# A change to a kernel

A Trainium2 kernel in raw Bass. Each change is traced through the code before it is run; then its result is given, and at the end why.

## The inputs

From the reference program:

~~~python
kernel_name = 'mk_cond_resid_d4_seqx_r4_4f458f'
~~~

The reference program's inputs, by name, type and shape:

~~~text
x: float32 [2, 1024, 256]
condB_zX: float32 [2]
condB_zY: float32 [2]
condB_zR: float32 [2]
itok_B_0_2: int32 [2]
itok_B_0_15: int32 [2]
fside_Bx8_0: float32 [2, 8]
condB_sharedgateprob: float32 [2]
L1_cond_W1: float32 [256, 64]
L1_cond_b1: float32 [64]
L1_cond_v: float32 [64]
L2_cond_fc1_w: float32 [1024, 256]
L2_cond_fc1_b: float32 [1024]
L2_cond_fc2_w: float32 [192, 1024]
L2_cond_fc2_b: float32 [192]
L2_cond_experts_w: float32 [16, 64, 1024]
L2_cond_experts_b: float32 [16, 64]
L3_cond_Wg: float32 [8, 256, 1024]
L3_cond_Wu: float32 [8, 256, 1024]
L3_cond_Wd: float32 [8, 1024, 256]
L3_cond_Sg: float32 [256, 1024]
L3_cond_Su: float32 [256, 1024]
L3_cond_Sd: float32 [1024, 256]
~~~

## The kernel

This version passes the check below. Parts that the changes do not touch are left out, as marked.

~~~python
import math
import concourse.bass as bass
from concourse import mybir
from contextlib import ExitStack
def stencil_attention_experts(nc, x_rows, x_sides, scalars, types, expert_ids, w1, b1, v, fc1_w, fc1_b, fc2_w, fc2_b,
                              experts_w, experts_b, moe_w, out):
    f32 = mybir.dt.float32
    f32r = mybir.dt.float32r
    i32 = mybir.dt.int32
    ALU = mybir.AluOpType
    ACT = mybir.ActivationFunctionType
    AX = mybir.AxisListType.X
    P = 128
    D, B, S = x_rows.shape
    DC = D // P
    T = B * S
    TB = 512
    NT = T // TB
    NTB = S // TB
# ... lines 20 to 22 left out
    KC = S // P
    E = moe_w.shape[0]
    EG = E - 1
    UP = DC * F
    SHARED = fc2_w.shape[3]
    NEG = -1e30
    PAIR = 2
    RING = 4
    GROUP = 32
# ... lines 32 to 38 stand in the diff
            return ctx.enter_context(nc.sbuf_tensor(name, shape, dt))
        def sem(name):
            return ctx.enter_context(nc.semaphore(name))
        xT = sb("xT", [P, DC, T])
        sc_in = sb("sc_in", [P, scalars.shape[0]])
        ids = sb("ids", [1, B], i32)
        c0 = sb("c0", [P, B])
# ... lines 46 to 81 left out
        x_nb = early("x_nb", [P, DC, S])
        x_up = early("x_up", [P, B, DC, S])
        x_dn = early("x_dn", [P, B, DC, S])
        poly = early("poly", [P, B, DC, S])
        outer_t = place("outer_t", top[0] - 16 * KB, [P, B, DC, S], f32r)[:, :, 1, :]
        ident = early("ident", [P, P])
        beside = early("beside", [P, DC, P])
        beside_zx = early("beside_zx", [P, DC, P])
# ... lines 90 to 123 left out
        ctx_parts = place("ctx_parts", FREE, [P, B, D], f32r)
        x_tok = x_up[:, :, :, :].rearrange("p b c (h s) -> p b (c h) s", s=D)
        HALF = TB // 2
        attn = x_dn[:, 0, 0, 0:TB].rearrange("p (h s) -> p h s", h=NTB)
# ... lines 128 to 134 left out
        probs_t = poly[:, :, 0, :].rearrange("p b (k l) -> p b k l", l=P)
# ... lines 136 to 151 left out
        silu0 = place("silu0", FCH + 12 * KB, [P, 2, TB])
        silu1 = place("silu1", FCH + 16 * KB, [P, TB])
        hidden0 = place("hidden0", FCH + 18 * KB, [P, TB])
        p5_copy = place("p5_copy", FREE, [P, TB])
        u_sum = place("u_sum", FREE + 2 * KB, [P, TB])
        hidden1 = place("hidden1", FREE + 4 * KB, [P, TB])
        ps = ctx.enter_context(nc.psum_tensor("ps", [P, 8, TB], f32))
# ... lines 159 to 165 stand in the diff
        SUMS = slice(KC, KC + KC * KC)
        EX, F_OUT, F_IN = (slice(0, KC * KC), slice(KC * KC, KC * KC + KC), slice(KC * KC + KC, KC * KC + 2 * KC))
        beside_done = sem("beside_done")
        beside_scaled = sem("beside_scaled")
        near_seeded = sem("near_seeded")
        banks_set = sem("banks_set")
        own_scaled = sem("own_scaled")
# ... lines 173 to 179 left out
        types_done = sem("types_done")
        masks_done = sem("masks_done")
        near_ps = sem("near_ps")
        scal_in = sem("scal_in")
        types_in = sem("types_in")
        ids_in = sem("ids_in")
        w1_in = sem("w1_in")
# ... lines 187 to 192 stand in the diff
        tokens_summed = sem("tokens_summed")
        fc1_in = [sem(f"fc1_in{c}") for c in range(DC)]
        fc_in = sem("fc_in")
        piece_in = [sem(f"piece_in{q}") for q in range(RAWS)]
        dve_step = sem("dve_step")
        coef_done = sem("coef_done")
        pool_step = sem("pool_step")
        poly_done = sem("poly_done")
        v_done = sem("v_done")
        x1_done = sem("x1_done")
# ... lines 203 to 266 left out
        h1_ready = sem("h1_ready")
        down0_done = sem("down0_done")
        down1_done = sem("down1_done")
        acc_read = sem("acc_read")
        last_down = sem("last_down")
        last_scaled = sem("last_scaled")
        last_added = sem("last_added")
# ... lines 274 to 279 stand in the diff
        ROUNDS = 2
        GROUPS = ROUNDS * FC
        def earlier(e, i, by):
            return (e, i - by) if i >= by else (e - 1, i - by + GROUPS)
        def starts(e, i, n):
            return isinstance(e, int) and e * GROUPS + i < n
        def fc2_cols(tile):
# ... lines 287 to 293 left out
        def _(sp):
            def x_load(b, h):
                s0, s1 = ((0, CUTS[0][1] + 8), (CUTS[0][1] + 8, S))[h]
                sp.dma_start(xT[:, :, b * S + s0:b * S + s1],
                             x_rows[:, b, s0:s1].rearrange("(c p) s -> p c s", p=P)).then_inc(x_in[b][h], 16)
            def neighbours_load():
                sp.dma_start(x_up[:, 1, :, :], x_sides[0, :, :].rearrange("(c p) s -> p c s", p=P)) \
                  .then_inc(rows_in, 16)
                sp.wait_ge(x1_done, NTB)
                sp.dma_start(x_nb[:, :, 1:S - 1], x_rows[:, 1, 0:S - 2].rearrange("(c p) s -> p c s", p=P)) \
# ... lines 304 to 310 stand in the diff
                sp.dma_start(b1_sb[side, :], b1.unsqueeze(1)).then_inc(w1_in, 16)
                sp.dma_start(v_sb[side, :], v.unsqueeze(1)).then_inc(w1_in, 16)
            fc1_load(0)
            fc1_load(1)
            sp.dma_start(raw[:, UP:UP + FC2], fc2_w.rearrange("p c k m -> p (c k m)")).then_inc(fc_in, 16)
            def expert_load(b, tile, done, bias_done):
                eid = sp.value_load(ids[0:1, b:b + 1], min_val=0, max_val=experts_w.shape[0] - 1)
                sp.dma_start(tile, experts_w[ds(eid, 1), :, :, :, :].rearrange("e p c k m -> (e p) (c k m)")) \
                  .then_inc(done, 16)
                sp.dma_start(out_bias[SHARED:P, b, :],
                             experts_b[ds(eid, 1), :].rearrange("e (m c) -> (e m) c", c=DC)).then_inc(bias_done, 16)
            sp.wait_ge(ids_in, 16)
            expert_load(0, raw[:, UP + FC2:FCW], fc_in, bias_in)
            x_load(1, 0)
            x_load(1, 1)
            neighbours_load()
            expert_load(1, raw_1[:, :, :].rearrange("p n m -> p (n m)"), fc_in_1, bias_in_1)
            def piece_load(e, k):
                src = moe_w[e, k, :, :] if isinstance(e, int) else \
                    moe_w[ds(e, 1), k, :, :].rearrange("e p w -> (e p) w")
                sp.dma_start(piece[:, k % RAWS, 0:S1, :], src.rearrange("p (t m) -> p t m", m=P)) \
                  .then_inc(piece_in[k % RAWS], 16)
            sp.wait_ge(fc_split, FCW // LOW)
            for k in range(FC):
                if k >= RAWS:
                    sp.wait_ge(wlo_done, k - RAWS + 1)
                piece_load(0, k)
            with sp.Fori(1, E) as e:
                for k in range(FC):
                    sp.wait_ge(wlo_done, e * FC + k - RAWS + 1)
# ... lines 341 to 343 left out
            for n, (r, h, c) in enumerate(order):
                t = 2 * r + h
                if n == len(order) - 1:
                    sp.wait_ge(last_added, 1)
                else:
                    sp.wait_ge(acc_read, (E - 1) * ROUNDS * 4 + n + 1)
                sp.dma_start(out.rearrange("(c p) t -> p c t", p=P)[:, c, t * TB:(t + 1) * TB],
                             xT[:, c, t * TB:(t + 1) * TB]).then_inc(stored, 16)
            sp.wait_ge(stored, 16 * NT * DC)
        @block.gpsimd
        def _(pool):
# ... lines 355 to 378 left out
            for part in range(PARTS):
                fill_where(spots[:, part], ALU.not_equal, (1.0, -1.0, -1.0)[part], [[-GROUP, TILES], [-1, KC]], 1,
                           -KC * part).then_inc(spots_done, 1)
            nc.gpsimd.iota(counts[0], [[P, KC]], base=1, channel_multiplier=1, allow_small_or_imprecise_dtypes=True)
            nc.gpsimd.iota(counts[1], [[-P, KC]], base=S, channel_multiplier=-1, allow_small_or_imprecise_dtypes=True)
            nc.gpsimd.memset(counts[2], float(S - 1)).then_inc(consts_done, 1)
            pool_steps = [6]
            def link(ins):
                pool_steps[0] += 1
                ins.then_inc(pool_step, 1)
                pool.wait_ge(pool_step, pool_steps[0])
            pool.wait_ge(types_in, 16)
            link(nc.gpsimd.tensor_copy(type_f[:, :], type_i[:, :]))
            for i in range(2):
                link(nc.gpsimd.tensor_scalar(sel[:, i, :], type_f[:, :], float(i), None, ALU.is_equal))
            link(nc.gpsimd.tensor_scalar(place_f[:, :], sel[:, 0, :], -2.0, 2.0, ALU.mult, ALU.add))
            link(nc.gpsimd.tensor_tensor(place_f[:, :], place_f[:, :], sel[:, 1, :], ALU.subtract))
            nc.gpsimd.tensor_copy(type_place[:, :], place_f[:, :]).then_inc(types_done, 1)
            pool.wait_ge(w1_in, 80)
            nc.gpsimd.tensor_tensor(v_wide[:, :], ones[:, :], v_sb[:, 0:1].to_broadcast([2 * A, P]),
                                    ALU.mult).then_inc(v_done, 1)
            pool.wait_ge(rows_in, 16)
            pool.dma_start(x_up[:, 1, :, :], x_sides[1, :, :].rearrange("(c p) s -> p c s", p=P),
                           accum_op=ALU.add).then_inc(rows_summed, 16)
            pool.wait_ge(tokens_in, 16)
            pool.dma_start(x_nb[:, :, 1:S - 1], x_rows[:, 1, 2:S].rearrange("(c p) s -> p c s", p=P),
                           accum_op=ALU.add).then_inc(tokens_summed, 16)
            pool.wait_ge(last_scaled, 1)
            xs = xT[:, DC - 1, (NT - 1) * TB:NT * TB]
            nc.gpsimd.tensor_tensor(xs, xs, p5_copy[:, :], ALU.add).then_inc(last_added, 1)
        @block.scalar
        def _(act):
            act.dma_start(sc_in[:, :], scalars.partition_broadcast(P)).then_inc(scal_in, 16)
            act.dma_start(type_i[:, :], types.partition_broadcast(P)).then_inc(types_in, 16)
            act.dma_start(ids[:, :], expert_ids.unsqueeze(0)).then_inc(ids_in, 16)
            def stencil_poly(b, h):
                s0, s1 = CUTS[h]
                act.wait_ge(x_in[b][h], 16)
                nc.scalar.activation(poly[:, b, :, s0:s1], xT[:, :, b * S + s0:b * S + s1], ACT.Identity,
                                     bias=c0[:, b:b + 1], scale=neg_zr[:, b:b + 1]).then_inc(poly_done, 1)
            def mask_source(b):
                act.wait_ge(types_done, 1)
                act.wait_ge(consts_done, 1)
# ... lines 422 to 435 stand in the diff
                                     bias=b1_sb[:, 0:1]).then_inc(attn_done, 1)
            def score_layers():
                act.wait_ge(attn_ps, 2 * NTB)
                nc.scalar.activation(attn_1, ps[:, 4, :], ACT.Tanh, bias=b1_sb[:, 0:1]).then_inc(attn_done, 1)
            def tokens_out(b, r):
                act.wait_ge(tok_ps, 2 * b + r + 1)
                if b > 0:
                    act.wait_ge(x1_done, NTB * (b + 1))
                nc.scalar.activation(x_tok[:, b, r * KC // 2:(r + 1) * KC // 2, :].rearrange("p k d -> p (k d)"),
                                     ps[:, TOK_BANK[b][r]:TOK_BANK[b][r] + 2, :].rearrange("p n t -> p (n t)"),
                                     ACT.Copy).then_inc(tok_done, 1)
# ... lines 447 to 453 left out
            def inner_exps(h):
                act.wait_ge(probs_asked, h + 1)
                part = probs[:, 1, h * KC // NTB:(h + 1) * KC // NTB]
                nc.scalar.activation(part, part, ACT.Exp).then_inc(probs_done, 1)
# ... lines 458 to 465 left out
            def context_out(b):
                act.wait_ge(ctx_ps, b + 1)
                nc.scalar.activation(ctx_parts[:, b, :], ps[:, CTX_BANK[b], 0:D], ACT.Copy).then_inc(ctx_hi_done, 1)
            def own_scaling():
                act.wait_ge(own_recip_done, 1)
                for k in range(KC // NTB, KC):
                    last = nc.scalar.activation(probs[:, 0, k, :], probs[:, 0, k, :], ACT.Copy,
                                                scale=own_recip[:, k:k + 1])
                last.then_inc(own_scaled, 1)
            def transposed_out(b, h):
                act.wait_ge(probst_ps, NTB * b + h + 1)
                nc.scalar.activation(probs_t[:, b, h * KC // NTB:(h + 1) * KC // NTB, :].rearrange("p k l -> p (k l)"),
                                     ps[:, 4 * b + h, :], ACT.Copy).then_inc(probst_done, 1)
            def fc_weights(first, last):
                for i in range(first, last):
                    nc.scalar.activation(fcw_hi[:, i * FCP:(i + 1) * FCP], raw[:, i * FCP:(i + 1) * FCP],
                                         ACT.Copy).then_inc(fc_hi_split, 1)
            def down_weights():
                nc.scalar.activation(fc2_cols(fcw_hi)[:, :, 0:SHARED], raw_2, ACT.Copy).then_inc(fc_hi_split, 1)
                nc.scalar.activation(fc2_cols(fcw_hi)[:, :, SHARED:P], raw_0, ACT.Copy).then_inc(fc_hi_split, 1)
            def x2_high(tb):
                for c in range(DC):
                    act.wait_ge(x2_summed, DC * tb + c + 1)
                    nc.scalar.activation(x2_hi[:, tb, c, :], xT[:, c, tb * TB:(tb + 1) * TB],
                                         ACT.Copy).then_inc(x2_hi_done, 1)
            def piece_high(e, k, after_round=True):
# ... lines 492 to 495 left out
                nc.scalar.activation(w_hi[k][:, :, :], piece[:, k % RAWS, A11:RT, :], ACT.Copy).then_inc(whi_done, 1)
            def tokens_high(p, i):
                if i < T4:
# ... lines 499 to 501 left out
                    src = xT[:, c, tb * TB:(tb + 1) * TB]
# ... lines 503 to 505 left out
                nc.scalar.activation(xc_hi[p][i][:, :], src, ACT.Copy).then_inc(xhi_done, 1)
            act.wait_ge(beside_done, 1)
            nc.scalar.activation(table_probe[:, :], ident[0:A, 0:1], ACT.Tanh)
            act.wait_ge(scal_in, 16)
            act.wait_ge(beside_done, 1 + DC)
            nc.scalar.activation(beside_zx[:, :, :], beside[:, :, :], ACT.Copy, scale=sc_in[:, ZX:ZX + 1]) \
# ... lines 512 to 529 stand in the diff
            score_layer(1)
            chunk_exponentials(1, 4)
            tokens_out(0, 0)
            chunk_exponentials(4, KC)
            outer_exps(0)
            factor_exps()
            tokens_out(0, 1)
# ... lines 537 to 566 left out
            def expert_high(h):
                act.wait_ge(fc_in_1, 16)
                act.wait_ge(down_done, RING + FC + (h + 1) * FC // 2)
                nc.scalar.activation(expert_cols(fcw_hi, h), raw_cols(h), ACT.Copy).then_inc(part_hi_done, 1)
            act.wait_ge(bias_in, 16 * (2 + B))
            for tb in range(NT):
                for k in range(FC):
# ... lines 574 to 580 left out
                    nc.scalar.activation(h_hi[:, k % RING, :], stage[:, n % PAIR, :], ACT.Copy).then_inc(fc_hi_done, 1)
                    for stage_of_1 in between.get((tb, k), []):
                        stage_of_1()
                    if (tb, k) == (NTB, 0):
                        act.wait_ge(pooled_ps, NT * DC)
            def seed(e, i):
# ... lines 587 to 590 left out
                nc.scalar.activation(ps[:, BANK_B + i % 2, :], ps[:, BANK_A, :], ACT.Copy).then_inc(seeded, 1)
            def p5_out(e, i):
# ... lines 593 to 596 left out
                nc.scalar.activation(p5_copy[:, :], ps[:, BANK_E, :], ACT.Copy).then_inc(p5_copied, 1)
# ... lines 598 to 609 left out
            def hidden0_high(e, i):
# ... lines 611 to 614 left out
                nc.scalar.activation(h0_hi[:, i % 2, :], hidden0[:, :], ACT.Copy).then_inc(h0_hi_done, 1)
            def hidden1_high(e, i):
# ... lines 617 to 620 left out
                nc.scalar.activation(h1_hi[:, :], hidden1[:, :], ACT.Copy).then_inc(h1_hi_done, 1)
# ... lines 622 to 651 left out
            nc.scalar.activation(p5_copy[:, :], ps[:, ACC + 2 * DC - 1, :], ACT.Copy,
                                 scale=gate[:, E - 1, NT - 1:NT]).then_inc(last_scaled, 1)
        @block.vector
        def _(dve):
            steps = [0]
            def link(ins):
                steps[0] += 1
                ins.then_inc(dve_step, 1)
                dve.wait_ge(dve_step, steps[0])
# ... lines 661 to 665 left out
            nc.vector.memset(ctx_parts[:, :, :].bitcast(f32), 0.0).then_inc(cleared, 1)
# ... lines 667 to 672 left out
            link(nc.vector.tensor_tensor(c0[:, :], sc_in[:, ZX:ZX + B], sc_in[:, ZY:ZY + B], ALU.add))
            link(nc.vector.tensor_scalar(c0[:, :], c0[:, :], -2.0, 1.0, ALU.mult, ALU.add))
            link(nc.vector.tensor_tensor(c0[:, :], c0[:, :], sc_in[:, ZR:ZR + B], ALU.add))
            nc.vector.tensor_scalar(neg_zr[:, :], sc_in[:, ZR:ZR + B], -1.0, None, ALU.mult).then_inc(coef_done, 1)
            def cut(b, h):
                return (h * TB, (h + 1) * TB) if b == 0 else CUTS[h]
            def gates():
                link(nc.vector.tensor_scalar(one_less_sg[:, :], sc_in[:, SG:SG + B], -1.0, 1.0, ALU.mult, ALU.add))
                for b in range(B):
                    blocks = slice(b * NTB, (b + 1) * NTB)
                    link(nc.vector.tensor_scalar(gate[:, 0:EG, blocks],
                                                 wide(sc_in[:, GP + b * EG:GP + (b + 1) * EG], 2, [P, EG, NTB]),
                                                 one_less_sg[:, b:b + 1], None, ALU.mult))
                    link(nc.vector.tensor_copy(gate[:, EG, blocks], sc_in[:, SG + b:SG + b + 1].to_broadcast([P, NTB])))
# ... lines 687 to 707 stand in the diff
                part = poly[:, b, :, s0:s1]
# ... lines 709 to 721 stand in the diff
                    nc.vector.tensor_tensor(fcw_lo[:, i * LOW:(i + 1) * LOW], raw[:, i * LOW:(i + 1) * LOW],
                                            fcw_hi[:, i * LOW:(i + 1) * LOW].bitcast(f32),
                                            ALU.subtract).then_inc(fc_split, 1)
            def down_low(h):
                def part(tile, columns):
                    ks = slice(h * FC // 2, (h + 1) * FC // 2)
                    return tile.rearrange("p (c k) m -> p c k m", c=DC)[:, :, ks, columns]
                for i, columns in enumerate((slice(0, SHARED), slice(SHARED, P))):
                    dve.wait_ge(fc_hi_split, DC + i + 1)
                    nc.vector.tensor_tensor(part(fc2_cols(fcw_lo), columns), part((raw_2, raw_0)[i], slice(None)),
                                            part(fc2_cols(fcw_hi), columns).bitcast(f32),
                                            ALU.subtract).then_inc(fc_split, 1)
            def expert_low(h):
# ... lines 735 to 750 stand in the diff
            def flag_of(b):
                return blend[:, b, P:P + KC * KC].rearrange("p (k c) -> p k c", c=KC)
            def half(h):
                return slice(h * KC // NTB, (h + 1) * KC // NTB)
            def scores_of(b, h):
                if b == 0:
                    first = SCORE_BANKS[h][0]
# ... lines 758 to 761 left out
            def masked_scores(b, h):
                dve.wait_ge(masks_done, b + 1)
                dve.wait_ge(scores_ps, NTB * b + h + 1)
                link(nc.vector.tensor_tensor(pairs(probs[:, b, half(h)]), scores_of(b, h),
                                             mask_of(b).unsqueeze(1).unsqueeze(1).to_broadcast([P, KC // 4, 2, P]),
                                             ALU.add))
            def own_chunk_maxima(h):
                dve.wait_ge(masks_done, 1)
                dve.wait_ge(scores_ps, h + 1)
                for k in range(h * KC // NTB, (h + 1) * KC // NTB):
                    j, i = divmod(k % (KC // NTB), 2)
                    nc.vector.tensor_tensor_reduce(probs[:, 0, k, :], ps[:, SCORE_BANKS[h][i], j * P:(j + 1) * P],
                                                   mask_of(0), -1.0, -2 * NEG, ALU.add, ALU.min,
                                                   neg_inner[:, k:k + 1]).then_inc(chunks_asked, 1)
            def chunk_maxima(b, h):
                dve.wait_ge(scores_ps, NTB * b + h + 1)
# ... lines 778 to 780 left out
            def inner_maxima(b, h):
                link(nc.vector.tensor_reduce(inner_max[:, b, half(h)], probs[:, b, half(h)], AX, ALU.max))
# ... lines 783 to 785 left out
            def outer_maxima(b):
                dve.wait_ge(maxima_done, NTB * (b + 1))
                link(nc.vector.tensor_tensor(flagged[:, b], flag_of(b), wide(chunk_max[:, b, :], 1, KK), ALU.add))
                link(nc.vector.tensor_reduce(outer_max[:, b, :], flagged[:, b], AX, ALU.max))
            def row_maxima(b):
                outer_maxima(b)
                link(nc.vector.tensor_tensor(row_max[:, b, :], inner_max[:, b, :], outer_max[:, b, :], ALU.max))
            def factors():
                dve.wait_ge(chunks_asked, KC)
                link(nc.vector.tensor_tensor(apart[:, :], neg_inner[:, :], outer_max[:, 0, :], ALU.add))
                nc.vector.tensor_scalar(exp_in[:, 0, F_OUT], apart[:, :], 0.0, None, ALU.min) \
                  .then_inc(factors_asked, 1)
                nc.vector.tensor_scalar(exp_in[:, 0, F_IN], apart[:, :], -1.0, 0.0, ALU.mult, ALU.min) \
                  .then_inc(factors_asked, 1)
            def diagonal(h):
                part = x_nb[:, h, 0:TB].rearrange("p (k l) -> p k l", l=P)
                link(nc.vector.tensor_tensor(part, ps[:, 4 + h, :].rearrange("p (k l) -> p k l", l=P),
                                             wide(ident[:, :], 1, [P, KC // NTB, P]), ALU.mult))
                link(nc.vector.tensor_reduce(col[:, half(h)], part, AX, ALU.add))
            def outer_exponents(b):
                if b == 0:
                    dve.wait_ge(cols_ps, NTB)
# ... lines 808 to 811 left out
                link(nc.vector.tensor_tensor(ex.rearrange("p (m i) k -> p m i k", i=2),
                                             flag_of(b).rearrange("p k (m i) -> p m i k", i=2),
                                             wide(by_token, 3, [P, KC // 2, 2, KC]), ALU.add))
# ... lines 815 to 817 left out
                else:
                    link(less)
                    nc.vector.tensor_tensor(exp_in[:, b, F_OUT], outer_max[:, b, :], row_max[:, b, :],
                                            ALU.subtract).then_inc(exps_asked, 1)
            def inner_exponents(b, h):
                nc.vector.tensor_tensor(probs[:, b, half(h)], probs[:, b, half(h)],
                                        wide(row_max[:, b, half(h)], 2, [P, KC // NTB, P]),
                                        ALU.subtract).then_inc(probs_asked, 1)
            def inner_sums(b, h):
                dve.wait_ge(probs_done, h + 1)
                link(nc.vector.tensor_reduce(denom[:, b, half(h)], probs[:, b, half(h)], AX, ALU.add))
            def outer_denominators(b):
# ... lines 830 to 832 left out
                nc.vector.tensor_reduce(outer_sum[:, b, :], ps[:, SUM_BANK[b], SUMS].rearrange("p (c k) -> p k c", k=KC),
                                        AX, ALU.add).then_inc(outer_read, 1)
                dve.wait_ge(outer_read, b + 1)
                link(nc.vector.tensor_tensor(outer_sum[:, b, :], outer_sum[:, b, :],
                                             out_counted[:, :] if b == 0 else exp_out[:, b, F_OUT], ALU.mult))
            def own_sums_scaled():
                counts = blend[:, 0, P + KC * KC:]
                dve.wait_ge(chunk_exps, KC)
                link(nc.vector.tensor_tensor(denom[:, 0, :], denom[:, 0, :], counts, ALU.mult))
                dve.wait_ge(factors_done, 1)
                link(nc.vector.tensor_tensor(denom[:, 0, :], denom[:, 0, :], exp_out[:, 0, F_IN], ALU.mult))
                link(nc.vector.tensor_tensor(out_counted[:, :], exp_out[:, 0, F_OUT], counts, ALU.mult))
            def denominators(b):
                link(nc.vector.tensor_tensor(denom[:, b, :], denom[:, b, :], outer_sum[:, b, :], ALU.add))
                if b > 0:
                    link(nc.vector.tensor_tensor(denom[:, b, :], denom[:, b, :], blend[:, b, P + KC * KC:], ALU.mult))
                link(nc.vector.reciprocal(recip[:, b, :], denom[:, b, :]))
                if b == 0:
                    nc.vector.tensor_tensor(own_recip[:, :], recip[:, b, :], exp_out[:, b, F_IN], ALU.mult) \
                      .then_inc(own_recip_done, 1)
                    dve.wait_ge(own_recip_done, 1)
            def own_scaling(b, h):
                scale = own_recip[:, half(h)] if b == 0 else recip[:, b, half(h)]
                nc.vector.tensor_tensor(probs[:, b, half(h)], probs[:, b, half(h)],
                                        wide(scale, 2, [P, KC // NTB, P]), ALU.mult) \
                  .then_inc(probs_scaled, 1)
            def outer_scaling(b):
                shape = [P, TILES, PARTS, KC]
                nc.vector.tensor_tensor(outer_w[:, b, :].rearrange("p (j g k) -> p j g k", j=TILES, k=KC)[:, :, 0:PARTS, :],
                                        exp_out[:, b, F_OUT].unsqueeze(1).unsqueeze(1).to_broadcast(shape),
                                        recip[:, b, :].unsqueeze(1).unsqueeze(1).to_broadcast(shape), ALU.mult) \
                  .then_inc(outer_scaled, 1)
            def part_masks():
                dve.wait_ge(spots_done, PARTS)
                nc.vector.tensor_reduce(own_chunk[:, :], spots[:, :, :, :].rearrange("p g j k -> p k (g j)"), AX,
                                        ALU.add).then_inc(masked_parts, 1)
                nc.vector.tensor_reduce(low_part[:, :], spots[:, 1:PARTS].rearrange("p g j k -> p g (j k)"), AX,
                                        ALU.add, negate=True).then_inc(masked_parts, 1)
            def ctx_low(b):
                dve.wait_ge(ctx_hi_done, b + 1)
                dve.wait_ge(masked_parts, 2)
                nc.vector.scalar_tensor_tensor(ctx_parts[:, b, :], ps[:, CTX_BANK[b], 0:D], low_part[:, 1:2],
                                               ctx_parts[:, b, :].bitcast(f32), ALU.mult,
                                               ALU.subtract).then_inc(ctx_done, 1)
            def outer_rows_split(b):
# ... lines 878 to 880 left out
                link(nc.vector.scalar_tensor_tensor(outer_rows[:, b, :], ps[:, 4 * b + 2, 0:P], low_part[:, 0:1],
                                                    outer_rows[:, b, :].bitcast(f32), ALU.mult, ALU.subtract))
            def outer_spread(b, h):
                shape = [P, KC // NTB, P]
                nc.vector.tensor_tensor(outer_t[:, b, h * TB:(h + 1) * TB]
                                        .rearrange("p (k l) -> p k l", l=P),
                                        wide(outer_rows[:, b, :].bitcast(f32), 1, shape),
                                        wide(own_chunk[:, half(h)], 2, shape), ALU.mult).then_inc(outert_done, 1)
            def pooled_added(tb):
                b, h = tb // NTB, tb % NTB
                for c in range(DC):
                    dve.wait_ge(pooled_ps, DC * tb + c + 1)
                    xs = xT[:, c, tb * TB:(tb + 1) * TB]
                    nc.vector.tensor_tensor(xs, xs, ps[:, 4 * b + 2 * c + h, :], ALU.add).then_inc(x2_summed, 1)
            def x2_low(tb):
                for c in range(DC):
                    dve.wait_ge(x2_hi_done, DC * tb + c + 1)
                    nc.vector.tensor_tensor(x2_lo[:, tb, c, :], xT[:, c, tb * TB:(tb + 1) * TB],
                                            x2_hi[:, tb, c, :].bitcast(f32), ALU.subtract).then_inc(x2_done, 1)
            def piece_sums(e, k):
# ... lines 901 to 903 left out
                nc.vector.tensor_tensor(w[S1], w[A21], w[A22], ALU.add).then_inc(wsum_done, 1)
# ... lines 905 to 913 left out
            def token_block(p, h, c):
                return xT[:, c, (2 * p + h) * TB:(2 * p + h + 1) * TB]
# ... lines 916 to 923 left out
                    dve.wait_ge(xsum_done, 4 * p + 1)
                    nc.vector.tensor_tensor(t2, b22, t1, ALU.subtract).then_inc(xsum_done, 1)
                    dve.wait_ge(xsum_done, 4 * p + 3)
                    nc.vector.tensor_tensor(t4, b21, t2, ALU.subtract).then_inc(xsum_done, 1)
            def tokens_low(p, i):
                dve.wait_ge(xhi_done, XT * p + i + 1)
# ... lines 930 to 941 stand in the diff
            own_chunk_maxima(1)
            chunk_maxima(0, 1)
            outer_maxima(0)
            outer_exponents(0)
            factors()
            own_sums_scaled()
# ... lines 948 to 956 left out
            pooled_added(0)
            x2_low(0)
            pooled_added(1)
            down_low(0)
            up_low(2, 3)
            between = {(0, 0): [lambda: up_low(3, 4), lambda: stencil_square(1, 0)],
# ... lines 963 to 970 stand in the diff
                       (1, 0): [lambda: diagonal(1), lambda: row_maxima(1)],
                       (1, 1): [lambda: outer_exponents(1), lambda: inner_exponents(1, 0),
                                lambda: inner_exponents(1, 1)],
                       (1, 2): [lambda: gates(), lambda: inner_sums(1, 0), lambda: inner_sums(1, 1)],
                       (1, 4): [lambda: outer_denominators(1), lambda: denominators(1), lambda: outer_scaling(1),
                                lambda: own_scaling(1, 0)],
# ... lines 977 to 998 left out
            def gate1_seed(e, i):
# ... lines 1000 to 1002 left out
                nc.vector.tensor_tensor(ps[:, BANK_E, :], ps[:, BANK_B + i % 2, :], p5_copy[:, :],
                                        ALU.add).then_inc(g1_seeded, 1)
            for tb in range(NT):
                b = tb // NTB
                for k in range(FC):
# ... lines 1008 to 1013 left out
                    for part in ahead.get((tb, k), []):
                        part()
# ... lines 1016 to 1018 left out
                if tb == NTB:
                    dve.wait_ge(bias_in_1, 16)
                for c in range(DC):
                    xs = xT[:, c, tb * TB:(tb + 1) * TB]
                    nc.vector.scalar_tensor_tensor(xs, ps[:, FC_OUT + c, :], out_bias[:, b, c:c + 1], xs,
                                                   ALU.add, ALU.add).then_inc(fc_summed, 1)
# ... lines 1025 to 1029 left out
            def hidden0_mul(e, i):
# ... lines 1031 to 1033 left out
                nc.vector.tensor_tensor(hidden0[:, :], silu0[:, i % 2, :], ps[:, BANK_B + i % 2, :],
                                        ALU.mult).then_inc(hidden0_done, 1)
# ... lines 1036 to 1040 left out
            def up1_sum(e, i):
                n = e * GROUPS + i
                dve.wait_ge(p7_ps, n + 1)
                nc.vector.tensor_tensor(u_sum[:, :], ps[:, BANK_B + i % 2, :], p5_copy[:, :],
                                        ALU.add).then_inc(u1_done, 1)
            def hidden1_mul(e, i):
# ... lines 1047 to 1049 left out
                nc.vector.tensor_tensor(hidden1[:, :], silu1[:, :], u_sum[:, :], ALU.mult).then_inc(hidden1_done, 1)
            def output_added(e, r, h, c):
# ... lines 1052 to 1054 left out
                nc.vector.scalar_tensor_tensor(xs, ps[:, ACC + DC * h + c, :], g, xs,
                                               ALU.mult, ALU.add).then_inc(acc_read, 1)
# ... lines 1057 to 1101 left out
        def _(pe):
            def mm(out_ap, lhsT, rhs, first, last, shared=False):
                return nc.tensor.matmul(out_ap, lhsT, rhs, start=first, stop=last, skip_group_check=shared)
            def score_layer(h):
                pe.wait_ge(x1_done, h + 1)
                for c in range(DC):
                    chunks = xT[:, c, h * TB:(h + 1) * TB].rearrange("p (j i l) -> p i j l", i=2, l=P)
                    for i, side in enumerate(sides):
                        last = mm(ps[side, LAYER_BANK[h], 0:HALF].rearrange("p (j l) -> p j l", l=P), w1_sb[:, c, :],
                                  chunks[:, i], c == 0, c == DC - 1, True)
                last.then_inc(attn_ps, 1)
            def score_layers():
                pe.wait_ge(x1_done, 2 * NTB)
                for c in range(DC):
                    for h in range(NTB):
                        last = mm(ps[sides[h], 4, :], w1_sb[:, c, :], xT[:, c, S + h * TB:S + (h + 1) * TB],
# ... lines 1118 to 1120 left out
            def to_tokens(b, r, first=0, end=KC // 2):
                if r == 1 and TOK_BANK[b][1] == TOK_BANK[b][0]:
                    pe.wait_ge(tok_done, 2 * b + 1)
                for k in range(first, end):
                    for c in range(DC):
                        at = k * D + c * P
                        s0 = b * S + (r * KC // 2 + k) * P
                        last = nc.tensor.transpose(ps[:, TOK_BANK[b][r] + at // TB, at % TB:at % TB + P],
                                                   xT[:, c, s0:s0 + P], ident[:, :])
                if end == KC // 2:
                    last.then_inc(tok_ps, 1)
            def scores(b, h):
                if b == 0:
                    pe.wait_ge(attn_done, h + 1)
                    for i, side in enumerate(sides):
                        last = mm(ps[:, SCORE_BANKS[h][i], 0:HALF], v_wide[side, :], attn[side, h, :], True, True)
                    last.then_inc(scores_ps, 1)
                else:
                    pe.wait_ge(attn_done, NTB + 1)
                    mm(ps[:, 4 + h, :], v_wide[sides[h], :], attn_1[sides[h], :], True, True).then_inc(scores_ps, 1)
            def score_columns(b, h):
                for j in range(HALF // P):
                    for i, side in enumerate(sides):
                        m = h * HALF // P + j
                        last = mm(ps[:, COL_BANKS[i], m * WIDE:(m + 1) * WIDE], attn[side, h, j * P:(j + 1) * P],
                                  v_wide[side, 0:WIDE], True, True)
                last.then_inc(cols_ps, 1)
            def outer_sums(b):
# ... lines 1149 to 1151 left out
                mm(ps[:, SUM_BANK[b], SUMS], ones[:, :], exp_wide[:, b, :, 0, :], True, True).then_inc(outer_ps, 1)
                for c in range(KC):
# ... lines 1154 to 1156 left out
                    last = mm(ps[tile, CTX_BANK[b], 0:D], exp_wide[:, b, c].rearrange("p g k -> p (g k)"),
# ... lines 1158 to 1162 left out
            def weights_transposed(b, h):
                if (b, h) == (0, 1):
                    pe.wait_ge(own_scaled, 1)
                else:
                    pe.wait_ge(probs_scaled, (1, 0, 2, 3)[NTB * b + h])
                for i in range(KC // NTB):
                    last = nc.tensor.transpose(ps[:, 4 * b + h, i * P:(i + 1) * P],
                                               probs[:, b, h * KC // NTB + i, :], ident[:, :])
                last.then_inc(probst_ps, 1)
            def pooled(b, h):
                pe.wait_ge(probst_done, NTB * b + h + 1)
                def own(c):
                    for i in range(TB // P):
                        k = h * (TB // P) + i
                        mm(ps[:, 4 * b + 2 * c + h, i * P:(i + 1) * P], x_tok[:, b, k, c * P:(c + 1) * P],
                           probs_t[:, b, k, :], i == 0, False, True)
                def outer(c):
                    mm(ps[:, 4 * b + 2 * c + h, :], ctx_parts[:, b, c * P:(c + 1) * P],
                       outer_t[:, b, h * TB:(h + 1) * TB], False, True, True).then_inc(pooled_ps, 1)
                own(0)
                pe.wait_ge(outert_done, NTB * b + h + 1)
                if b > 0:
                    own(1)
                pe.wait_ge(ctx_done, b + 1)
                outer(0)
                if b == 0:
                    own(1)
                outer(1)
# ... lines 1191 to 1212 stand in the diff
            pe.wait_ge(v_done, 1)
            scores(0, 0)
            score_layer(1)
            to_tokens(0, 0, KC // 4)
            scores(0, 1)
            score_columns(0, 0)
# ... lines 1219 to 1235 left out
            def split_mm(out_ap, parts, first, last, seeded=False):
                (wh, wl), (xh, xl) = parts
                mm(out_ap, wh, xh, first, False, seeded)
                mm(out_ap, wh, xl, False, False, seeded)
                return mm(out_ap, wl, xh, False, last, seeded)
# ... lines 1241 to 1273 left out
            def down_high_first(e, i, h):
# ... lines 1275 to 1277 left out
                for c in range(DC):
                    bank = ps[:, ACC + DC * h + c, :]
                    mm(bank, w_hi[k][:, D0 - 1 + c, :], high, False, False, True)
                    mm(bank, w_lo[k][:, D0 - 1 + c, :], high, False, False, True)
                pe.wait_ge((h0_ready, h1_ready)[h], n + 1)
                for c in range(DC):
                    last = mm(ps[:, ACC + DC * h + c, :], w_hi[k][:, D0 - 1 + c, :], low, False, True, True)
                last.then_inc((down0_done, down1_done)[h], 1)
            def down_by_chunk(e, i):
                k, n = i % FC, e * GROUPS + i
                pe.wait_ge(h0_hi_done, n + 1)
                for c in range(DC):
                    bank = ps[:, ACC + c, :]
                    mm(bank, w_hi[k][:, D0 - 1 + c, :], h0_hi[:, i % 2, :], False, False, True)
                    mm(bank, w_lo[k][:, D0 - 1 + c, :], h0_hi[:, i % 2, :], False, False, True)
                    if c == 0:
                        pe.wait_ge(h0_ready, n + 1)
                    mm(bank, w_hi[k][:, D0 - 1 + c, :], h0_lo[:, i % 2, :], False, True, True).then_inc(last_down, 1)
# ... lines 1296 to 1339 left out
            for tb in range(NT):
                b = tb // NTB
                for kind, k in ORDER:
# ... lines 1343 to 1352 left out
                    else:
# ... lines 1354 to 1361 left out
                        if tb == NTB and k % (FC // 2) == 0:
# ... lines 1363 to 1388 left out
def kernel(x, condB_zX, condB_zY, condB_zR, itok_B_0_2, itok_B_0_15, fside_Bx8_0, condB_sharedgateprob,
# ... lines 1390 to 1395 left out
    P = 128
# ... lines 1397 to 1400 left out
    D = x.shape[2]
    DC = D // P
# ... lines 1403 to 1417 left out
    arrays = {
        "x_rows": x.transpose(2, 0, 1)[features],
# ... lines 1420 to 1440 left out
    B, S, _ = x.shape
    args.append(nc.dram_tensor("out_x", (D, B * S), mybir.dt.float32, kind="ExternalOutput").ap())
    stencil_attention_experts(nc, *args)
    r = run_bass_kernel_spmd(nc, [given], core_ids=[0])
    return np.ascontiguousarray(r.results[0]["out_x"].reshape(DC, P, B, S).transpose(2, 3, 1, 0).reshape(B, S, D))
~~~

## The check

Each version is built for the chip and then run in the instruction-level simulator with its race detector on. The run must end, and the outputs must be finite and agree with the reference within bounds. A version can fail by a data race, a semaphore race, a deadlock, NaN or inf, wrong values, a read of memory that it has not written, or a refusal by the build. The simulator fills memory that was never written with NaN and refuses most reads of bytes that still belong to an earlier tile. The race detector takes semaphore waits and drains, with what follows from them, as order. Queue order serves between TensorE's matmuls and transposes, except in the row-tile case below; on another engine it does not order a compute instruction's write after an earlier compute instruction's read, whatever the distance. It also counts as data races, when nothing orders them, two engines on one PSUM bank and 32-partition quadrant, reads included; two matmuls from different row tiles of one tiling mode into one bank and quadrant; and two Pool instructions in which different Q7 cores both read or both write the same 16 partitions, the cores being counted from each operand's start partition. A wait on an engine's compute instruction covers its earlier compute instructions. Most reads of SBUF or PSUM bytes last written under another tensor's name are refused, padding included.

## Change 1, to the kernel above

~~~diff
--- before.py
+++ after.py
@@ -32,7 +32,7 @@
     TILES = P // GROUP
     PARTS = 3
     ds = bass.ds
-    WARM = 5
+    WARM = 4
     FILL = [4, 2]
     with ExitStack() as ctx:
         def sb(name, shape, dt=f32):
@@ -159,7 +159,7 @@
         FC_OUT = 2
         ACC = 0
         BANK_A, BANK_E, BANK_B = 4, 5, 6
-        NEAR_BANK = 2
+        NEAR_BANKS = [2, 6, 4]
         TOK_BANK = [[6, 6], [6, 6]]
         SUM_BANK = [2, 6]
         WIDE = TB // KC
@@ -187,6 +187,7 @@
         bias_in = sem("bias_in")
         bias_in_1 = sem("bias_in_1")
         x_in = [[sem(f"x_in{b}_{h}") for h in range(NTB)] for b in range(B)]
+        x_first_in = sem("x_first_in")
         rows_in = sem("rows_in")
         rows_summed = sem("rows_summed")
         tokens_in = sem("tokens_in")
@@ -274,6 +275,9 @@
         stored = sem("stored")
         ZX, ZY, ZR, SG, GP = 0, B, 2 * B, 3 * B, 4 * B
         CUTS = [(0, TB + 8), (TB + 8, S)]
+        QUARTER = TB // 2
+        STEPS = [(0, QUARTER), (QUARTER, TB), (TB, S)]
+        STEP_IN = [x_first_in, x_in[0][0], x_in[0][1]]
         block = ctx.enter_context(nc.Block())
         A21, A11, A12, A22, D0, D1, S1, S2, S3, S4 = range(RT)
         B11, B21, B22, T4, T1, T2, T3 = range(XT)
@@ -304,7 +308,8 @@
                   .then_inc(tokens_in, 16)
             def fc1_load(c):
                 sp.dma_start(raw[:, c * F:(c + 1) * F], fc1_w[:, c, :]).then_inc(fc1_in[c], 16)
-            x_load(0, 0)
+            for s0, s1, landed in ((0, QUARTER + 8, x_first_in), (QUARTER + 8, TB + 16, x_in[0][0])):
+                sp.dma_start(xT[:, :, s0:s1], x_rows[:, 0, s0:s1].rearrange("(c p) s -> p c s", p=P)).then_inc(landed, 16)
             x_load(0, 1)
             sp.dma_start(w1_sb[:, :, :], w1.rearrange("(p c) a -> p c a", p=P)).then_inc(w1_in, 16)
             for side in sides:
@@ -422,14 +427,15 @@
                 source = act.value_load(type_place[0:1, b:b + 1], min_val=0, max_val=PARTS - 1)
                 nc.scalar.activation(blend[:, b, :], blend_src[:, ds(source, 1), :].rearrange("p o n -> p (o n)"),
                                      ACT.Copy).then_inc(masks_done, 1)
-            def near_seed(h):
-                act.wait_ge(x_in[0][h], 16)
+            def near_seed(q):
+                s0, s1 = STEPS[q]
+                act.wait_ge(STEP_IN[q], 16)
                 for c in range(DC):
-                    nc.scalar.activation(ps[:, NEAR_BANK + DC * h + c, :], xT[:, c, h * TB:(h + 1) * TB], ACT.Copy,
+                    nc.scalar.activation(ps[:, NEAR_BANKS[q] + c, 0:s1 - s0], xT[:, c, s0:s1], ACT.Copy,
                                          scale=c0[:, 0:1]).then_inc(near_seeded, 1)
-            def squares(h):
-                nc.scalar.activation(poly[:, 0, :, h * TB:(h + 1) * TB], xT[:, :, h * TB:(h + 1) * TB],
-                                     ACT.Square).then_inc(poly_done, 1)
+            def squares(q):
+                s0, s1 = STEPS[q]
+                nc.scalar.activation(poly[:, 0, :, s0:s1], xT[:, :, s0:s1], ACT.Square).then_inc(poly_done, 1)
             def score_layer(h):
                 act.wait_ge(attn_ps, h + 1)
                 nc.scalar.activation(attn[:, h, :], ps[:, LAYER_BANK[h], 0:HALF], ACT.Tanh,
@@ -512,18 +518,17 @@
               .then_inc(beside_scaled, 1)
             act.wait_ge(coef_done, 1)
             act.wait_ge(banks_set, 1)
-            near_seed(0)
-            squares(0)
-            near_seed(1)
-            squares(1)
+            for q in range(len(STEPS)):
+                near_seed(q)
+                squares(q)
             act.dma_start(fc1_bias[:, :], fc1_b).then_inc(bias_in, 16)
             for b in range(B):
                 act.dma_start(out_bias[0:SHARED, b, :], fc2_b.rearrange("(p c) -> p c", c=DC)).then_inc(bias_in, 16)
-            act.wait_ge(fc1_in[0], 16)
-            fc_weights(0, 1)
             mask_source(0)
             act.wait_ge(w1_in, 80)
             score_layer(0)
+            act.wait_ge(fc1_in[0], 16)
+            fc_weights(0, 1)
             act.wait_ge(fc1_in[1], 16)
             fc_weights(1, 2)
             chunk_exponentials(0, 1)
@@ -687,21 +692,18 @@
             def stencil_square(b, h):
                 s0, s1 = cut(b, h)
                 part = poly[:, b, :, s0:s1]
-                dve.wait_ge(poly_done, NTB * b + h + 1)
+                dve.wait_ge(poly_done, len(STEPS) + h + 1)
                 link(nc.vector.tensor_tensor(part, part, xT[:, :, b * S + s0:b * S + s1], ALU.mult))
-            def stencil_tokens(b, h):
-                s0, s1 = h * TB, (h + 1) * TB
-                xb = xT[:, :, b * S:(b + 1) * S]
-                dve.wait_ge(x_in[b][h], 16)
-                if h == 0:
-                    nc.vector.tensor_scalar(x_nb[:, :, 0:1], xb[:, :, 1:2], 2.0, None, ALU.mult) \
-                      .then_inc(dve_step, 1)
-                else:
-                    nc.vector.tensor_scalar(x_nb[:, :, S - 1:S], xb[:, :, S - 2:S - 1], 2.0, None, ALU.mult) \
-                      .then_inc(dve_step, 1)
-                steps[0] += 1
+            def stencil_tokens(q):
+                s0, s1 = STEPS[q]
+                dve.wait_ge(STEP_IN[q], 16)
+                for edge, inner in ((0, 1), (S - 1, S - 2)):
+                    if s0 <= edge < s1:
+                        nc.vector.tensor_scalar(x_nb[:, :, edge:edge + 1], xT[:, :, inner:inner + 1], 2.0, None, ALU.mult) \
+                          .then_inc(dve_step, 1)
+                        steps[0] += 1
                 s0, s1 = max(s0, 1), min(s1, S - 1)
-                link(nc.vector.tensor_tensor(x_nb[:, :, s0:s1], xb[:, :, s0 - 1:s1 - 1], xb[:, :, s0 + 1:s1 + 1],
+                link(nc.vector.tensor_tensor(x_nb[:, :, s0:s1], xT[:, :, s0 - 1:s1 - 1], xT[:, :, s0 + 1:s1 + 1],
                                              ALU.add))
             def stencil_rows(b, h):
                 s0, s1 = CUTS[h]
@@ -709,13 +711,22 @@
                 dve.wait_ge(rows_summed, 16)
                 link(nc.vector.scalar_tensor_tensor(part, x_up[:, b, :, s0:s1], sc_in[:, ZX + b:ZX + b + 1], part,
                                                     ALU.mult, ALU.add))
-            def stencil_near(h):
-                dve.wait_ge(near_ps, h + 1)
-                dve.wait_ge(poly_done, h + 1)
-                part = poly[:, 0, :, h * TB:(h + 1) * TB]
+            def stencil_near(q):
+                s0, s1 = STEPS[q]
+                dve.wait_ge(near_ps, q + 1)
+                dve.wait_ge(poly_done, q + 1)
+                part = poly[:, 0, :, s0:s1]
                 link(nc.vector.scalar_tensor_tensor(part, part, neg_zr[:, 0:1],
-                                                    ps[:, NEAR_BANK + DC * h:NEAR_BANK + DC * (h + 1), :],
+                                                    ps[:, NEAR_BANKS[q]:NEAR_BANKS[q] + DC, 0:s1 - s0],
                                                     ALU.mult, ALU.add))
+            def stencil_end(q):
+                s0, s1 = STEPS[q]
+                ins = nc.vector.scalar_tensor_tensor(xT[:, :, s0:s1], x_nb[:, :, s0:s1], sc_in[:, ZY:ZY + 1],
+                                                     poly[:, 0, :, s0:s1], ALU.mult, ALU.add)
+                if q == 0:
+                    link(ins)
+                else:
+                    ins.then_inc(x1_done, 1)
             def up_low(first, last):
                 for i in LOWS[first:last]:
                     dve.wait_ge(fc_hi_split, i // 2 + 1)
@@ -735,16 +746,14 @@
                 dve.wait_ge(part_hi_done, h + 1)
                 nc.vector.tensor_tensor(expert_cols(fcw_lo, h), raw_cols(h), expert_cols(fcw_hi, h).bitcast(f32),
                                         ALU.subtract).then_inc(part_done, 1)
-            def stencil_last(b, h):
-                if b > 0:
-                    dve.wait_ge(tokens_summed, 16)
-                    edge, inner = ((0, 1), (S - 1, S - 2))[h]
-                    link(nc.vector.tensor_scalar(x_nb[:, :, edge:edge + 1],
-                                                 xT[:, :, b * S + inner:b * S + inner + 1], 2.0, None, ALU.mult))
+            def stencil_last(h):
+                dve.wait_ge(tokens_summed, 16)
+                edge, inner = ((0, 1), (S - 1, S - 2))[h]
+                link(nc.vector.tensor_scalar(x_nb[:, :, edge:edge + 1], xT[:, :, S + inner:S + inner + 1], 2.0, None,
+                                             ALU.mult))
                 s0, s1 = h * TB, (h + 1) * TB
-                nc.vector.scalar_tensor_tensor(xT[:, :, b * S + s0:b * S + s1], x_nb[:, :, s0:s1],
-                                               sc_in[:, ZY + b:ZY + b + 1], poly[:, b, :, s0:s1],
-                                               ALU.mult, ALU.add).then_inc(x1_done, 1)
+                nc.vector.scalar_tensor_tensor(xT[:, :, S + s0:S + s1], x_nb[:, :, s0:s1], sc_in[:, ZY + 1:ZY + 2],
+                                               poly[:, 1, :, s0:s1], ALU.mult, ALU.add).then_inc(x1_done, 1)
             KK = [P, KC, KC]
             def mask_of(b):
                 return blend[:, b, 0:P]
@@ -930,12 +939,15 @@
                 src = token_block(p, *((0, 0), (0, 1), (1, 1))[i]) if i < T4 else x_sum[:, i - T4, :]
                 nc.vector.tensor_tensor(xc_lo[p][i][:, :], src, xc_hi[p][i][:, :].bitcast(f32),
                                         ALU.subtract).then_inc(xlo_done, 1)
-            stencil_tokens(0, 0)
-            stencil_tokens(0, 1)
+            stencil_tokens(0)
+            stencil_tokens(1)
             stencil_near(0)
-            stencil_last(0, 0)
+            stencil_end(0)
             stencil_near(1)
-            stencil_last(0, 1)
+            stencil_end(1)
+            stencil_tokens(2)
+            stencil_near(2)
+            stencil_end(2)
             own_chunk_maxima(0)
             chunk_maxima(0, 0)
             part_masks()
@@ -963,8 +975,8 @@
                        (0, 1): [lambda: stencil_rows(1, 0)],
                        (0, 2): [lambda: stencil_square(1, 1)],
                        (0, 3): [lambda: stencil_rows(1, 1)],
-                       (0, 4): [lambda: stencil_last(1, 0)],
-                       (0, 5): [lambda: stencil_last(1, 1), lambda: down_low(1)],
+                       (0, 4): [lambda: stencil_last(0)],
+                       (0, 5): [lambda: stencil_last(1), lambda: down_low(1)],
                        (0, 6): [lambda: x2_low(1)],
                        (0, 7): [lambda: masked_scores(1, 0), lambda: maxima(1, 0), lambda: diagonal(0),
                                 lambda: masked_scores(1, 1), lambda: maxima(1, 1)],
@@ -1191,22 +1203,24 @@
             def keep_warm(n, bank=2):
                 for _ in range(n):
                     mm(ps[:, bank, 0:P], ident[:, :], ident[:, :], True, True)
-            def neighbours(h):
+            def neighbours(q):
+                s0, s1 = STEPS[q]
                 for c in range(DC):
-                    pe.wait_ge(near_seeded, DC * h + c + 1)
-                    last = mm(ps[:, NEAR_BANK + DC * h + c, :], beside_zx[:, c, :], xT[:, 1 - c, h * TB:(h + 1) * TB],
-                              False, True, True)
+                    pe.wait_ge(near_seeded, DC * q + c + 1)
+                    last = mm(ps[:, NEAR_BANKS[q] + c, 0:s1 - s0], beside_zx[:, c, :],
+                              xT[:, 1 - c, s0:s1], False, True, True)
                 last.then_inc(near_ps, 1)
             pe.wait_ge(cleared, 1)
-            for i in range(DC * NTB):
-                last = mm(ps[:, NEAR_BANK + i, :], ctx_parts[:, 0, 0:P], ctx_parts[:, :, :].rearrange("s b d -> s (b d)"),
-                          True, True)
+            for q, (s0, s1) in enumerate(STEPS):
+                for c in range(DC):
+                    last = mm(ps[:, NEAR_BANKS[q] + c, 0:s1 - s0], ctx_parts[:, 0, 0:P],
+                              ctx_parts[:, :, :].rearrange("s b d -> s (b d)")[:, 0:s1 - s0], True, True)
             last.then_inc(banks_set, 1)
             pe.wait_ge(beside_done, 1)
             keep_warm(WARM, 0)
             pe.wait_ge(beside_scaled, 1)
-            neighbours(0)
-            neighbours(1)
+            for q in range(len(STEPS)):
+                neighbours(q)
             pe.wait_ge(w1_in, 80)
             score_layer(0)
             to_tokens(0, 0, 0, KC // 4)
~~~

### Trace

1. Diff by hunk:
 - `WARM` 5 to 4: fewer matmuls into bank 0.
 - `NEAR_BANK = 2` becomes `NEAR_BANKS = [2, 6, 4]`: pairs 2-3, 6-7, 4-5.
 - New semaphore `x_first_in`.
 - `QUARTER`, `STEPS`, `STEP_IN`: three column steps for batch 0.
 - The first load on SP is split into two DMAs.
 - `near_seed`, `squares` take a step q (ACT; PSUM, `poly`, `near_seeded`, `poly_done`).
 - The ACT order changes: a loop over steps, and `score_layer(0)` goes ahead of `fc_weights(0, 1)`.
 - DVE: `stencil_square` threshold; `stencil_tokens`, `stencil_near` by step; new `stencil_end`; `stencil_last` only for batch 1; a new call order.
 - PE: `neighbours` by step, and the zeroing matmuls by step.

2. Sizes. `neighbours` uses `1 - c`, so DC = 2. `CUTS` has two entries for h in `range(NTB)`, so NTB = 2, S = 1024, KC = 8; `sc_in` slices and the two batches give B = 2. QUARTER = 256, so STEPS = (0,256), (256,512), (512,1024).

3. Do the loads cover every column? The first DMA brings 0:264 on `x_first_in`, the second 264:528 on `x_in[0][0]`. `x_load(0, 1)` starts at `CUTS[0][1] + 8` = 528 and runs to 1024. No gap and no overlap. `stencil_tokens(0)` reads 0:257, inside the first. `stencil_tokens(1)` reads 255:513, inside the first two, both already waited for on DVE. `stencil_tokens(2)` reads 511:1024 with all three waited for. On ACT, step 1 reads 256:264 from the first load, which `near_seed(0)` waited for. Coverage holds.

4. Are the PSUM seeds accumulated properly? The zeroing matmul for bank 6 writes 0:256 with start true, leaving those columns' bits set on all four quadrants. ACT waits `banks_set` >= 1, whose increment is on the last zeroing matmul. Then `near_seed(1)` writes 0:256, and `neighbours(1)` uses start false on the same columns. The Trainium skill's PSUM page says that engine writes leave the bits alone and that a matmul adds where the bit is set, so the seed is kept. `keep_warm(WARM, 0)` touches only bank 0. Banks 4-5 use 512 columns, one full bank each.

5. Counts. `near_seeded` gets 2 per step: PE waits 1,2 then 3,4 then 5,6. `near_ps` gets one per step; DVE waits q+1 = 1, 2, 3. `poly_done` gets 3 from `squares`, after which `stencil_poly` takes it to 4 and 5; `stencil_square` waits 3+h+1 = 4, 5. `x1_done`: `stencil_end(0)` is linked on `dve_step` instead, `stencil_end(1)` gives 1, `stencil_end(2)` gives 2, `stencil_last` gives 3 and 4. These fit `score_layer`'s h+1 and the `NTB * (b + 1)` waits.

6. Do banks 6-7 clash with `to_tokens(0, 0, 0, KC // 4)`, whose `TOK_BANK` is 6? That PE call follows `score_layer(0)`, which waits `x1_done` >= 1. `stencil_end(1)` makes that increment after the linked `stencil_near(1)` has read banks 6-7. The DVE read is therefore finished before the transposes write. `LAYER_BANK` stands in lines left out; at `x1_done` = 1 the pair still in use is 4-5, as it was before the change.

7. Does `stencil_end(0)` overwrite something still read? It writes `xT[:, :, 0:256]`. ACT's reads are covered by `poly_done` >= 1 and PE's by `near_ps` >= 1. `stencil_tokens(1)` reads column 255, and it is called before with its add linked. Settled for this step.

8. The same question for `stencil_end(1)`, which writes `xT[:, :, 256:512]` in place. DVE's order is now `stencil_end(1)`, `stencil_tokens(2)`. For q = 2, `s0, s1 = max(s0, 1), min(s1, S - 1)` gives 512:1023, and the add reads `xT[:, :, s0 - 1:s1 - 1]` = 511:1022. Column 511 is the last column that `stencil_end(1)` writes. The old code ran `stencil_tokens(0, 0)` and `stencil_tokens(0, 1)` both before any update, so column 511 was still the input.

9. What orders that write and that read? For q = 1 the code takes `ins.then_inc(x1_done, 1)`, which has no wait on DVE. `stencil_tokens(2)` then has `dve.wait_ge(STEP_IN[q], 16)`, a load semaphore of `x_in[0][1]`, which says nothing of a DVE write. The edge instruction for column 1023 has `.then_inc(dve_step, 1)` with `steps[0] += 1`, again without a wait. Next comes the reading `tensor_tensor`, and its `link` wait is after it. No DVE wait on `x1_done` and no drain lies between. The Trainium skill's VectorE page states that the engine's pipeline DRAIN does not make a same-engine read after write safe. One instruction lies between them, which can hide stale data on silicon, but the detector takes only waits and drains as order. This is a read-after-write race on `xT[:, 0:2, 511]`.

10. Could the value be right even when ordered? With the write landed, `x_nb[:, :, 512]` becomes updated x[511] + input x[513]. The stencil needs the input value, so column 512 of batch 0 would be wrong too. The race comes first, because the detector sees the pair at the read.

11. Remaining places. `stencil_near(2)` reads banks 4-5 after `near_ps` >= 3, and `stencil_end(2)` follows its link. ACT's reads of 512:1024 are covered by `poly_done` >= 3. PE's `score_layer(0)` reads 0:512: the linked `stencil_end(0)` precedes the increment by `stencil_end(1)`. Moving `score_layer(0)` ahead of the `fc1_in[0]` wait on ACT makes no cycle in the printed lines, since the `fc1_load` calls printed on SP wait for neither. Operands are unchanged in kind, with one PSUM input per DVE instruction.

12. Weighing: loads, seeds, banks and counts hold. The fault is `stencil_tokens(2)` reading column 511 behind an unwaited in-place write by `stencil_end(1)`, present on every schedule since both stand in that program order. The forecast is a data race on `xT`, with wrong values behind it were the race not reported.

Verdict before the run: it fails with a data race (chance of passing: 3 in 100).

### Result

The version failed with a data race.

~~~text
RaceCondition: Single-core race (core 0)
READ(xT) without proper synchronization with prior op WRITE(xT) which is DVE instruction #17, but this READ is only synchronized with DVE instructions through #16.
Prior Instruction I-1840 : DVE TensorScalarPtr wait:S[dve_step]>=9 out=[dt.float32@xT_set+256:[[4096, 128], [2048, 2], [1, 256]]] in=[dt.float32@x_nb_59_set+256:[[2048, 128], [1024, 2], [1, 256]], dt.float32@sc_in_set+2:[[24, 128], [1, 1]], dt.float32@poly_62_set+256:[[4096, 128], [1024, 2], [1, 256]]] op0=AluOpType.mult reverse0=False op1=AluOpType.add reverse1=False apply_transpose=False is_tensor_scalar_addr=False is_scalar_tensor_tensor=True is_tensor_tensor_scan=False negate_second_output=False  update:S[x1_done]++1
Current Instruction I-1843 : DVE TensorTensor out=[dt.float32@x_nb_59_set+512:[[2048, 128], [1024, 2], [1, 511]]] in=[dt.float32@xT_set+511:[[4096, 128], [2048, 2], [1, 511]], dt.float32@xT_set+513:[[4096, 128], [2048, 2], [1, 511]]] op=AluOpType.add  update:S[dve_step]++1
~~~

## Trying a fix

Steps 8 to 10 found this. Instruction I-1840, DVE #17, is `stencil_end(1)` writing `xT` columns 256 to 511; I-1843 is the add of `stencil_tokens(2)`, reading from offset 511. DVE is known complete only through #16. Column 512's sum must be taken beforehand, from the input.

~~~diff
--- before.py
+++ after.py
@@ -703,5 +703,5 @@
                           .then_inc(dve_step, 1)
                         steps[0] += 1
-                s0, s1 = max(s0, 1), min(s1, S - 1)
+                s0, s1 = s0 + 1, min(s1 + 1, S - 1)
                 link(nc.vector.tensor_tensor(x_nb[:, :, s0:s1], xT[:, :, s0 - 1:s1 - 1], xT[:, :, s0 + 1:s1 + 1],
                                              ALU.add))
~~~

The sums now cover 1:257, 257:513 and 513:1023, still without gap. `stencil_tokens(1)` reads 256:514, inside the loads up to 528, and is linked before either in-place write. `stencil_tokens(2)` reads 512:1024, clear of `stencil_end(1)`, so race and wrong value both go. No count or call order changes. What remains is a second fault in the new bank pairs or the ACT order, where left-out lines matter. Chance of passing: 88 in 100.

The patched version passed the check.

The run confirms that the shifted sums close the race and keep the results within bounds; the patched version was not run on a chip. It cures the fault: `stencil_tokens(2)` reads no column that `stencil_end(1)` writes. No wait, load or step of the change is given up. Calling `stencil_tokens(2)` ahead of `stencil_end(1)` would do too, but would hold that update for the load behind `x_in[0][1]`.

## Why change 1 failed

The deciding rule comes from the message and from the stated check: only waits and drains, with what follows from them, count as order between a DVE write and a later DVE read. In the kernel before the change, `stencil_tokens(0, 1)` ran before either update of batch 0.

A chip would be harmed (not run). The VectorE page says one intervening DVE op removes the stale read, and the edge instruction is one. The add would then get the updated column, where the stencil needs the input.

The trace in hindsight. The forecast was right. Steps 8 and 9 decided it, and the message names the pair they found.

Step 5 assumes the calls of `stencil_poly`, and step 6 assumes `LAYER_BANK`; both stand in lines left out. The pass of the patched version, which leaves loads, banks and thresholds alone, settles for the simulator the doubts of steps 3 to 7 and 11.

Step 10's second fault, the updated value used for column 512, was not run on its own. The patched version does not have it, since `stencil_tokens(1)` forms that column's sum before either update.

To carry over. When an in-place stencil is split into steps and updates are moved ahead of a later step's neighbour sums, check the halo column at each cut: the later step must neither read a column already overwritten nor rely on DVE program order for it.
